# A change to a kernel

A Trainium2 kernel in raw Bass. Each change is traced through the code before it is run; then its result is given, and at the end why.

## The inputs

The reference program's inputs, by name, type and shape:

~~~text
L0_attn_a_x: float32 [4, 1024, 256]
L0_attn_a_w_qkv: float32 [256, 768]
L0_attn_a_w_out: float32 [256, 256]
L0_attn_a_ln_scale: float32 [16]
L0_attn_a_ln_bias: float32 [16]
L0_attn_b_delta: float32 [256, 16, 1]
L0_attn_b_alpha: float32 [256, 16, 1]
L0_attn_b_beta: float32 [256, 16, 1]
L0_attn_b_gamma: float32 [256, 16]
L0_ffn_gate_w: float32 [16, 256]
L0_ffn_w1: float32 [16, 352, 256]
L0_ffn_w2: float32 [16, 256, 176]
L0_ffn_shared_w1: float32 [704, 256]
L0_ffn_shared_w2: float32 [256, 352]
~~~

## The kernel

This version passes the check below. Parts that the changes do not touch are left out, as marked.

~~~python
from contextlib import ExitStack
import numpy as np
import concourse.bass as bass
from concourse import mybir
F32 = mybir.dt.float32
F32R = mybir.dt.float32r
BF16 = mybir.dt.bfloat16
ACT = mybir.ActivationFunctionType
ALU = mybir.AluOpType
AX = mybir.AxisListType
P = 128
B, N, E = 4, 1024, 256
H, D = 16, 16
KE = E // P
NT = N // P
G = 4
NG = NT // G
GT = G * P
H2 = 2 * H
PARTS = 6
KP = PARTS * D
EPS = 1e-5
ONE = 1
NX, TOPK, IH, SH = 16, 6, 176, 352
# ... lines 25 to 27 left out
Q = 4
# ... lines 29 to 31 left out
BLOCKS_MAX = 87
ROUND = 1.5 * 2.0 ** 23
SLOTS = []
def attention(nc, x, w_qkv, w_out, ln_affine, rope, ident_in, x1):
    ctx = ExitStack()
    with ctx:
        def sb(name, shape, dt=F32):
            return ctx.enter_context(nc.sbuf_tensor(name, shape, dt))
        def sem(name):
            return ctx.enter_context(nc.semaphore(name))
        psum = ctx.enter_context(nc.psum_tensor("attn_psum", [P, 8, 512], F32))
        HU = 8
        NU = 2 * B
        VS = D + 1
# ... lines 46 to 52 stand in the diff
        wq_l = sb("wq_l", [P, KE, 3 * E], F32R)
        wo_h = sb("wo_h", [P, KE, E], F32R)
        wo_l = sb("wo_l", [P, KE, E], F32R)
        xa = sb("xa", [P, NT, E])
        xr = sb("xr", [P, 2, 2, E])
        stats = sb("stats", [P, NT, 6])
        mv = sb("mv", [P, NT, 2])
        rstd = sb("rstd", [P, NT])
# ... lines 61 to 66 stand in the diff
        cs = sb("cs", [P, 4, GT])
        sq = sb("sq", [P, 4, GT])
        qt = sb("qt", [P, 2, 4, N], F32R)
        kt = sb("kt", [P, 2, 4, N], F32R)
        v = sb("v", [P, 2, NT * VT + 32 - VS])
        a = sb("a", [P, RA, 2, 512])
        inv = sb("inv", [P, 2, G, Q])
        ot = sb("ot", [P, 512])
# ... lines 75 to 85 stand in the diff
        FILLS = [(i, lo, min(lo + B * N, BLOCKS_MAX * P)) for i in range(3) for lo in range(0, BLOCKS_MAX * P, B * N)]
        s_fill = sem("s_fill")
        s_const = sem("s_const")
        s_ident = sem("s_ident")
        s_wq = sem("s_wq")
        s_made = sem("s_made")
        s_wh = sem("s_wh")
# ... lines 93 to 97 left out
        s_stat = sem("s_stat")
        s_eps = sem("s_eps")
        s_rstd = sem("s_rstd")
        s_xn = sem("s_xn")
        s_t = sem("s_t")
        s_ta = sem("s_ta")
        s_td = sem("s_td")
# ... lines 105 to 113 stand in the diff
        s_a2 = sem("s_a2")
        s_ad1 = sem("s_ad1")
        s_ad = sem("s_ad")
        s_av = sem("s_av")
        s_ot = sem("s_ot")
        s_otT = sem("s_otT")
        s_rec = sem("s_rec")
# ... lines 121 to 131 left out
        NB = len(BLOCKS)
        QUAD = 2 * NB
        ITEMS = 2 * QUAD
        TOTAL = NU * ITEMS
        def item(n):
            return n // ITEMS, n % ITEMS // QUAD, n % QUAD // 2, n % 2
# ... lines 138 to 140 left out
        on_act = lambda n: n % QUAD == 7
# ... lines 142 to 145 left out
        def turns(unit):
            b, odd = unit // 2, unit % 2
            at = {}
            if unit < NU - 1:
                early = 0 if unit < 0 else 4 if unit == 0 else 12
                at |= {("P", i): s - early for i, s in enumerate((2, 3, 9, 10) if odd else (5, 6, 10, 11) if unit == 0 else (0, 2, 8, 9))}
                at |= {("C", i): s - early for i, s in enumerate((6, 7, 13, 14) if odd else (8, 9, 13, 14) if unit == 0 else (4, 6, 12, 13))}
                at |= {("V", 0): (18 if odd else 17) - early}
                at |= {("R", i): s - early for i, s in enumerate((22, 23, 25, 27) if odd else (21, 22, 24, 26))}
            if not odd and b > 0:
                at |= {("AO", i): s for i, s in enumerate((3, 4, 16, 17))}
                at |= {("Y", i): s for i, s in enumerate((7, 8, 20, 21))}
# ... lines 158 to 164 stand in the diff
        ORDER = sorted(((unit, *k) for unit in range(-1, NU + 1) for k in turns(unit)),
                       key=lambda k: ITEMS * k[0] + turns(k[0])[k[1:]])
        TURN = {k: n for n, k in enumerate(ORDER)}
        SLOT = {k: ITEMS * k[0] + turns(k[0])[k[1:]] for k in ORDER}
        def turns_at(n):
            return [k for k in ORDER if SLOT[k] == n]
        LN = {b: 2 if b == 1 else ITEMS * (2 * b - 3) + 8 for b in range(1, B)}
        by_act = lambda k: k[1] in ("C", "V", "VV")
        N_TA = [sum(by_act(k) for k in ORDER[:n]) for n in range(len(ORDER) + 1)]
# ... lines 174 to 180 stand in the diff
            for g in range(NG):
                sp.dma_start(xa[:, G * g:G * g + G, :], x[0, G * g:G * g + G, :, :].rearrange("t p e -> p t e")).then_inc(s_xa[g], 16)
            sp.dma_start(wq_f, w_qkv).then_inc(s_wq, 16)
            sp.dma_start(ident[:], ident_in).then_inc(s_ident, 16)
            sp.dma_start(consts[:], rope).then_inc(s_const, 16)
            for h in range(8):
                sp.dma_start(affine[D * h:D * h + D, :], ln_affine.rearrange("s d -> d s"), allow_slow_non_contiguous=True).then_inc(s_const, 16)
            sp.dma_start(wo_f, w_out).then_inc(s_const, 16)
            def rows_in(b):
                sp.wait_ge(s_t, TURN[2 * b - 4 if b > 1 else -1, "XT", 3] + 1)
                for g in range(NG):
                    sp.dma_start(xa[:, G * g:G * g + G, :], x[b, G * g:G * g + G, :, :].rearrange("t p e -> p t e")).then_inc(s_xa[g], 16)
            def residual_in(b, y):
                m = 2 * b + y // 2
                if m:
                    sp.wait_ge(s_store[y % 2], 16 * m)
                sp.dma_start(xr[:, y % 2], x[b, 2 * y:2 * y + 2, :, :].rearrange("t p e -> p t e")).then_inc(s_xr[y % 2], 16)
            def rows_out(b, y):
# ... lines 199 to 215 stand in the diff
                    rows_in(b + 2 if unit >= 0 else 1)
                finishes = not odd and b > 0
                if finishes:
                    for y in range(2):
                        residual_in(b - 1, y)
                    for y in range(2):
# ... lines 222 to 232 stand in the diff
            for y in range(2):
                sp.wait_ge(s_store[y], 16 * 2 * B)
            sp.wait_ge(s_fill, 16 * len(FILLS))
        @block.gpsimd
        def _(pool):
            pool.memset(v[:], 1.0).then_inc(s_made, 1)
            pool.memset(neg_half[:], -0.5).then_inc(s_made, 1)
            pool.memset(eps[:], EPS).then_inc(s_made, 1)
            pool.memset(head_eps[:], EPS).then_inc(s_made, 1)
            pool.wait_ge(s_made, 4)
            def token_rstd(b, g):
                n = NG * b + g
                pool.wait_ge(s_stat, n + 1)
                r = rstd[:, G * g:G * g + G]
                pool.tensor_tensor(r, mv[:, G * g:G * g + G, 1], eps[:], ALU.add).then_inc(s_eps, 1)
                pool.wait_ge(s_eps, n + 1)
                pool.tensor_tensor(r, r, neg_half[:, 0:G], ALU.pow).then_inc(s_rstd, 1)
            def causal(n):
# ... lines 251 to 253 left out
                if pool_squares(n):
                    pool.wait_ge(s_q1, n + 1)
                    pool.tensor_tensor(d, d, d, ALU.mult).then_inc(s_ad1, 1)
# ... lines 257 to 267 left out
                    causal(n)
                for b, start in LN.items():
                    if n in (start + 5, start + 9):
                        token_rstd(b, (n - start - 5) // 4)
        @block.scalar
        def _(act):
            def qk_columns(w, k, half):
# ... lines 275 to 280 stand in the diff
                    to, of = qk_columns(wq_h, k, half)
                    act.activation(to, of, ACT.Copy).then_inc(s_wh, 1)
            act.activation(wq_h[:, :, 2 * E:], wq_f[:, :, 2 * E:], ACT.Copy).then_inc(s_wh, 1)
            def square(n):
                u = item(n)[2]
                act.wait_ge(s_s, n + 1)
# ... lines 287 to 293 left out
            def keep_output(m):
                act.wait_ge(s_av, (QUAD * (m // 2) + LAST[m % 2] + 1) // 2)
# ... lines 296 to 298 left out
            def high_rows(unit, i):
                act.wait_ge(s_t, TURN[unit, "XT", i] + 1)
                act.activation(xh[:, i // 2, i % 2, :], T(TURN[unit, "XT", i]), ACT.Copy).then_inc(s_xh, 1)
            def high_out(unit, i):
                act.wait_ge(s_t, TURN[unit, "AO", i] + 1)
                act.activation(at_h[:, i % 2, :], T(TURN[unit, "AO", i]), ACT.Copy).then_inc(s_aT, 1)
            def scaled(unit, c):
# ... lines 306 to 321 stand in the diff
                act.wait_ge(s_t, n + 1)
# ... lines 323 to 328 stand in the diff
                    if 0 <= m < 4 * NU and n == QUAD * (m // 2) + LAST[m % 2] + LAG + 1:
                        keep_output(m)
                for unit, kind, i in turns_at(n):
                    if kind == "XT":
                        high_rows(unit, i)
                    if kind == "AO":
# ... lines 335 to 340 left out
                    if kind == "VV":
                        if unit < 0 and i == 0:
                            act.wait_ge(s_made, 4)
                        values_in(unit, i)
                    if kind == "V":
                        if unit < 0:
                            act.wait_ge(s_made, 4)
                        deviation(unit)
                for unit, kind, i in turns_at(n - 3):
                    if kind == "R":
                        high(unit, i)
        @block.vector
        def _(dve):
            def row_stats(b, i):
                if i % G == 0:
                    dve.wait_ge(s_xa[i // G], 16 * b + 16)
                dve.bn_stats(stats[:, i, :], xa[:, i, :]).then_inc(s_st, 1)
            def aggregate(b, g):
                dve.wait_ge(s_st, NT * b + G * g + G)
                dve.memset(pad[:], 0.0)
                for i in range(G * g, G * g + G):
                    last = dve.bn_aggr(mv[:, i, :], stats[:, i, :])
                last.then_inc(s_stat, 1)
            def normalise(b, i):
                if i % G == 0:
                    dve.wait_ge(s_rstd, NG * b + i // G + 1)
                dve.tensor_scalar(xa[:, i, :], xa[:, i, :], mv[:, i, 0:1], rstd[:, i:i + 1],
                                  ALU.subtract, ALU.mult).then_inc(s_xn, 1)
            def square(n):
# ... lines 370 to 373 left out
                dve.tensor_tensor(t, t, t, ALU.mult).then_inc(s_a, 1)
            def norm(m):
                unit, ql, qc = m // 4, m // 2 % 2, m % 2
# ... lines 377 to 379 left out
                dve.reciprocal(r, o[:, :, :, D]).then_inc(s_rec, 1)
                dve.wait_ge(s_rec, m + 1)
                if ql == 0 and unit % 2 == 0 and unit:
                    dve.wait_ge(s_t, TURN[unit, "AO", 2 * qc + 1] + 1)
                lo = Q * D * (2 * (unit % 2) + ql)
                to = ao[:, G * qc:G * qc + G, lo:lo + Q * D].rearrange("p i (h d) -> p i h d", d=D)
                dve.tensor_tensor(to, o[:, :, :, 0:D], r.unsqueeze(3).to_broadcast([P, G, Q, D]),
                                  ALU.mult).then_inc(s_nrm, 1)
            def low_rows(unit, i):
                dve.wait_ge(s_xh, 4 * (unit // 2 + 1) + i + 1)
                dve.tensor_tensor(xl[:, i // 2, i % 2, :], T(TURN[unit, "XT", i]), xh[:, i // 2, i % 2, :].bitcast(F32),
                                  ALU.subtract).then_inc(s_td, 1)
            def low_out(unit, i):
                dve.wait_ge(s_aT, 4 * (unit // 2 - 1) + i + 1)
                dve.tensor_tensor(at_l[:, i % 2, :], T(TURN[unit, "AO", i]), at_h[:, i % 2, :].bitcast(F32),
                                  ALU.subtract).then_inc(s_td, 1)
            def rotate(unit, c):
                n, g = TURN[unit, "P", c], c % 2
# ... lines 398 to 404 stand in the diff
                dve.tensor_tensor(t[:, 0, :], bank, cosines[:, GT * g:GT * g + GT], ALU.mult)
# ... lines 406 to 420 stand in the diff
                dve.wait_ge(s_t, TURN[unit, "Y", y] + 1)
                t = xr[:, y % 2]
                dve.tensor_tensor(t, t, T(TURN[unit, "Y", y]).rearrange("p (t e) -> p t e", e=E), ALU.add).then_inc(s_td, 1)
            for g in range(NG):
                for i in range(G * g, G * g + G):
                    row_stats(0, i)
                aggregate(0, g)
            for i in range(G):
                normalise(0, i)
            dve.wait_ge(s_wh, 5)
            for k in range(KE):
                for half in range(2):
                    to = wq_l[:, k, 0:2 * E].rearrange("p (j a r) -> p j a r", j=4, a=2)[:, :, half, :].rearrange("p j (c d) -> p j c d", d=D)
                    hi = wq_h[:, k, 0:2 * E].bitcast(F32).rearrange("p (j a r) -> p j a r", j=4, a=2)[:, :, half, :].rearrange("p j (c d) -> p j c d", d=D)
                    of = wq_f[:, k, 0:2 * E].rearrange("p (j c a d) -> p j a c d", j=4, a=2, d=D)[:, :, half]
                    dve.tensor_tensor(to, of, hi, ALU.subtract)
            dve.tensor_tensor(wq_l[:, :, 2 * E:], wq_f[:, :, 2 * E:], wq_h[:, :, 2 * E:].bitcast(F32), ALU.subtract).then_inc(s_wl, 1)
            for i in range(G, NT):
                normalise(0, i)
            for n in range(FIRST, END):
                if 0 <= n < TOTAL and not on_act(n):
                    square(n)
                for m in range(2 * n // QUAD - 4, 2 * n // QUAD + 2):
                    if 0 <= m < 4 * NU and n == QUAD * (m // 2) + LAST[m % 2] + LAG + 4:
# ... lines 445 to 452 left out
                for unit, kind, i in turns_at(n):
# ... lines 454 to 461 left out
                    if kind == "R":
                        standard(unit, i)
                    if kind == "Y":
                        residual(unit, i)
                for unit, kind, i in turns_at(n - 4):
                    if kind == "R":
                        low(unit, i)
# ... lines 469 to 471 left out
                if n == 20 - ITEMS:
                    dve.wait_ge(s_wh, 6)
                    dve.tensor_tensor(wo_l[:], wo_f, wo_h[:].bitcast(F32), ALU.subtract).then_inc(s_wl, 1)
        @block.tensor
        def _(pe):
            def bank_free(n):
# ... lines 478 to 481 left out
                else:
                    pe.wait_ge(s_td, N_TD[n - 1])
# ... lines 484 to 490 left out
            def transpose_rows(unit, i):
                b, g, k = unit // 2 + 1, i // 2, i % 2
                n = TURN[unit, "XT", i]
                pe.wait_ge(s_xn, NT * b + G * g + G)
                bank_free(n)
                for t in range(G):
                    last = pe.transpose(T(n)[:, t * P:(t + 1) * P], xa[:, G * g + t, k * P:(k + 1) * P], ident[:])
                last.then_inc(s_t, 1)
            def project(unit, c):
                w, j, g = unit + 1, c // 2, c % 2
                n = TURN[unit, "P", c]
                rows = 2 * (w // 2) - 2 if w >= 2 else -1
                pe.wait_ge(s_td, N_TD[TURN[rows, "XT", 3] + 1])
                bank_free(n)
                lo = j * E + (w % 2) * P
                three(T(n), lambda i, k: (wq_h, wq_l)[i][:, k, lo:lo + P], lambda i, k: (xh, xl)[i][:, g, k, :]).then_inc(s_t, 1)
            def turn(unit, c):
                n = TURN[unit, "C", c]
                pe.wait_ge(s_td, N_TD[TURN[unit, "P", c] + 1])
                bank_free(n)
                t = t_odd if c % 2 else sq[:, 2:4, :]
                pe.matmul(T(n), centre, t[:, 0, :], start=True, stop=False)
                pe.matmul(T(n), turned, t[:, 1, :], start=False, stop=True).then_inc(s_t, 1)
            def variance(unit):
                n = TURN[unit, "V", 0]
                pe.wait_ge(s_ta, N_TA[TURN[unit, "C", 3] + 1])
                bank_free(n)
                for t in range(G):
                    for c in range(4):
# ... lines 520 to 533 stand in the diff
                for t in (2 * i, 2 * i + 1):
                    g, lo = t // G, (t % G) * P
                    last = three(T(n)[:, (t % 2) * E:(t % 2) * E + E], lambda i, k: (xh, xl)[i][:, g, k, lo:lo + P],
                                 lambda i, k: (wq_h, wq_l)[i][:, k, 2 * E:])
                last.then_inc(s_t, 1)
            def transpose_out(unit, i):
                g, k = i // 2, i % 2
                n = TURN[unit, "AO", i]
                pe.wait_ge(s_nrm, 4 * (unit - 1) + 2 + g + 1)
                bank_free(n)
                for t in range(G):
                    last = pe.transpose(T(n)[:, t * P:(t + 1) * P], ao[:, G * g + t, k * P:(k + 1) * P], ident[:])
                last.then_inc(s_t, 1)
            def project_out(unit, y):
                n = TURN[unit, "Y", y]
                pe.wait_ge(s_td, N_TD[TURN[unit, "AO", 2 * (y // 2) + 1] + 1])
                bank_free(n)
                for t in (2 * y, 2 * y + 1):
                    lo = (t % G) * P
                    last = three(T(n)[:, (t % 2) * E:(t % 2) * E + E], lambda i, k: (at_h, at_l)[i][:, k, lo:lo + P],
                                 lambda i, k: (wo_h, wo_l)[i][:, k, :])
# ... lines 555 to 562 stand in the diff
                for j, col, tiles in BLOCKS[u][1]:
                    w = len(tiles) * P
                    for half in range(2):
                        lo = 64 * half
                        last = pe.matmul(S(n)[:, half, col:col + w], kt[lo:lo + 3 * D, unit % 2, c, j * P:(j + 1) * P],
                                         qt[lo:lo + 3 * D, unit % 2, c, tiles[0] * P:tiles[0] * P + w], start=True, stop=True)
                last.then_inc(s_s, 1)
            def values(n):
                unit, ql, u, _ = item(n)
# ... lines 572 to 577 left out
                if n % ITEMS == 1 and unit % 2 == 0:
                    pe.wait_ge(s_ta, N_TA[TURN[2 * b - 1, "VV", 3] + 1])
                if BLOCKS[u][1][0][0] == 0 and 2 * unit + ql > 0:
                    pe.wait_ge(s_nrm, 2 * (2 * unit + ql - 1) + qc + 1)
                for j, col, tiles in BLOCKS[u][1]:
                    w = len(tiles) * P
                    at_ = (tiles[0] - 4 * qc) * P
                    for h in range(Q):
                        lo = j * VT + (HU * (unit % 2) + Q * ql + h) * VS
# ... lines 587 to 590 left out
            def outputs(m):
                pe.wait_ge(s_ot, m + 1)
                for i in range(G):
# ... lines 594 to 596 left out
            for n in range(FIRST, END):
# ... lines 598 to 601 left out
                for m in range(2 * n // QUAD - 4, 2 * n // QUAD + 2):
                    if 0 <= m < 4 * NU and n == QUAD * (m // 2) + LAST[m % 2] + LAG + 4:
                        outputs(m)
                for unit, kind, i in turns_at(n):
# ... lines 606 to 615 left out
                    if kind == "R":
                        spread_out(unit, i)
                    if kind == "VV":
# ... lines 619 to 628 left out
def ffn_schedule(groups, blocks, gate_first, put_off):
    TT = 2 * NT
    group = {q: g for g, tiles in enumerate(groups) for q in tiles}
    alias = {group[q] for q in range(4, NT)}
    COST = {"stat": (0.4, 0.45, 0.3), "choose": (0.4, 0.55), "table": (0.05,), "shift": (0.3,),
            "rows": (0.45, 0.45, 0.45, 0.2), "lag": (0.55, 0.45, 0.45, 0.6, 0.4), "conv": (0.55,), "more": (0.55,)}
# ... lines 635 to 638 left out
    left = [("R", g, i) for g in range(len(groups)) for i in range(blocks[g])]
# ... lines 640 to 649 left out
    def add(ready, rank, *job):
        jobs.append((ready, rank, len(jobs) + len(pos), job))
    def allowed(job):
        kind = job[0]
# ... lines 654 to 666 left out
    def finished(job):
# ... lines 668 to 671 left out
        elif kind == "norm" and key[0] == 0:
            if key[1] + 3 < NT:
                add(t + 4, 0, "stat", 0, key[1] + 3)
        elif kind == "norm" and key[0] == 1:
            add(t + 2, 2, "lag", key[1])
        elif kind == "lag":
            at_act.setdefault(n + 1, []).append(("silu", key[0]))
            add(t + 2.5, 2, "conv", key[0])
        elif kind == "conv":
            add(t, 2, "stat", 2, key[0])
        elif kind == "choose":
            g = group[key[0]]
            if key[0] == groups[g][-1]:
                at_pe.setdefault(n + 1, []).append(("ranks", g))
                add(t + 2, 1, "places", g)
        elif kind == "places":
# ... lines 688 to 690 left out
            add(t + 2, 1, "table", g)
            add(t, 1, "shift", g)
        elif kind == "shift":
            at_act.setdefault(n + 1, []).append(("exp", key[0]))
            add(t + 3, 1, "weights", key[0])
        elif kind == "rows" and key[1] == B - 1 and key[0] < NT:
            add(t, 2, "stat", 1, key[0])
        if kind == "rows" and key[1] == B - 1 and key[0] in put_off:
            add(max(t, shared_at.get(key[0], 1e9) + 5), 2, "more", key[0])
    def sums_from(q):
        before = q - 3
# ... lines 702 to 704 left out
        if before >= 0:
            need.append(pos.get(("norm", 2, before), 1e9) if before < NT else
                        pos.get(("more", before) if before in put_off else ("rows", before, B - 1), 1e9) + 5)
        if q >= 2:
            need.append(pos.get(("conv", q - 2) if q - 2 < NT else ("rows", q - 2, B - 1), 1e9))
# ... lines 710 to 716 left out
    while True:
        item = None
        if n >= 0:
# ... lines 720 to 723 left out
            elif items and items[-1][0] == "L" and items[-1][2] != B - 1:
                item = ("L", items[-1][1], items[-1][2] + 1)
            elif q < TT and pos.get(("norm", 0, q) if q < NT else ("norm", 2, q - NT), 1e9) + 4 <= n:
# ... lines 727 to 730 left out
            elif soon:
                item = soon.pop(0)
            elif left and landed.get(left[0][1], 1e9) + 3 <= t:
# ... lines 734 to 736 left out
            elif not left and len(start) == TT and late:
# ... lines 738 to 740 left out
        else:
            if item is not None:
                if item[0] == "S" and item[3] == 0 and item[1] not in gate_first or item[0] == "L":
                    close_at[item[1]] = n
                if item[0] == "S" and item[2:] == (B - 1, 1):
                    shared_at[item[1]] = n
                    if ("rows", item[1], B - 1) in pos and item[1] in put_off:
# ... lines 748 to 830 left out
def feed_forward(nc, x1, w1, w2, gate, taps_in, ident_in, weights_t, x3, out):
    ctx = ExitStack()
    with ctx:
        def sb(name, shape, dt=F32):
            return ctx.enter_context(nc.sbuf_tensor(name, shape, dt))
        def sem(name):
            return ctx.enter_context(nc.semaphore(name))
# ... lines 838 to 840 left out
        ys = [nc.dram_tensor(f"ys{i}", (BLOCKS_MAX * P, E), F32, kind="Internal").ap() for i in range(3)]
        shared = nc.dram_tensor("ysh", (2, B, NT, P, E), F32, kind="Internal").ap()
# ... lines 843 to 846 left out
        WE = 2 * IH
# ... lines 848 to 871 left out
        before = sb("before", [P, P], F32R)
        ones = sb("ones", [P, P], F32R)
        taps = sb("taps_sb", [P, LAGS, E])
        rows = sb("rows", [P, 24, E])
# ... lines 876 to 878 left out
        NXI, NY = 5, 4
# ... lines 880 to 889 left out
        bias = sb("f_bias", [P, 4, B])
# ... lines 891 to 894 left out
        warm = sb("warm", [P, 2])
# ... lines 896 to 952 left out
        def stored(engine, n):
            for i in range(NY):
                engine.wait_ge(s_ys[i], 16 * len(range(i, OIX[n + 1], NY)))
# ... lines 956 to 960 left out
        EXPERTS = [NX, NX + 1, *range(NX)]
# ... lines 962 to 966 left out
        def _(sp):
# ... lines 968 to 972 left out
            def gate_up_rows(i):
                e, at = EXPERTS[i], 0
                for c, lo, hi in pieces(e * IH, e * IH + IH):
                    of = w1[:, c].rearrange("p (k g f) -> p k g f", k=KE, g=2)[:, :, :, lo:hi]
                    width = WE + NX if e == NX else WE
                    to = (ws[:, 0:KE * width] if e == NX else w[:, min(e, NX), 0:KE * width]).rearrange("p (k n) -> p k n", k=KE)
                    for k in range(KE):
                        sp.dma_start(to[:, k, 0:WE].rearrange("p (g f) -> p g f", g=2)[:, :, at:at + hi - lo],
                                     of[:, k]).then_inc(s_ws if i < 2 else s_w1, 16)
                    at += hi - lo
            def down_rows(i):
                e, to = EXPERTS[i], stage(i)
                if i >= 4:
                    sp.wait_ge(s["wl"], 2 * (i - 3))
                at = 0
                for c, lo, hi in pieces(e * IH, e * IH + P):
                    sp.dma_start(to[at:at + hi - lo, 0], w2[lo:hi, c]).then_inc(s_stage[i % 4], 16)
                    at += hi - lo
                for first in (16, 80):
                    at = first
                    for c, lo, hi in pieces(e * IH + P, e * IH + IH):
                        sp.dma_start(to[at:at + hi - lo, 1], w2[lo:hi, c]).then_inc(s_stage[i % 4], 16)
# ... lines 995 to 1003 left out
            def block_out(n):
                m = OIX[n]
                sp.wait_ge(s["y"], m + 1)
                if is_r(n):
# ... lines 1008 to 1010 left out
                    to = ys[g % 3][i * P:i * P + P, :]
                else:
                    _, q, b, _ = items[n]
                    to = shared[q // NT, b, q % NT]
                sp.dma_start(to, yo[:, m % NY]).then_inc(s_ys[m % NY], 16)
# ... lines 1016 to 1081 left out
        def _(pool):
# ... lines 1083 to 1090 left out
            pool.memset(warm[:], 0.0).then_inc(s["made"], 1)
# ... lines 1092 to 1099 left out
            def root(which, q):
# ... lines 1101 to 1103 left out
                pool.tensor_tensor(r, mv[:, k % 4, :, 1], eps[:], ALU.add).then_inc(s["eps"], 1)
                pool.tensor_tensor(minus, zero[:], mv[:, k % 4, :, 0], ALU.subtract).then_inc(s["minus"], 1)
# ... lines 1106 to 1109 left out
                pool.tensor_tensor(minus, minus, r, ALU.mult).then_inc(s["root"], 1)
            def scatter(q, b):
# ... lines 1112 to 1116 left out
                for k in range(TOPK):
                    at = idx[:, g % 3, local(q, b), k:k + 1]
                    pool.indirect_dma_start(xs[g % 3][0:NBK[g] * P, :], bass.IndirectOffsetOnAxis(at, 0), xn(q)[:, b, :],
                                            None).then_inc(s_sc[g], 16)
            def gather(q, b):
# ... lines 1122 to 1129 left out
                for k in range(TOPK):
                    at = idx[:, g % 3, local(q, b), k:k + 1]
                    pool.indirect_dma_start(rowset(q, b)[:, k, :], None, ys[g % 3][0:NBK[g] * P, :],
                                            bass.IndirectOffsetOnAxis(at, 0)).then_inc(s_rows[j % 4], 16)
# ... lines 1134 to 1141 left out
        def _(act):
            def high(n):
                i = XIX(n)
                act.wait_ge(s["t"], i + 1)
                if i >= 3:
                    act.wait_ge(s["g"], USERS[i - 3] + 1)
                act.activation(xt[:, i % 3], XT, ACT.Copy).then_inc(s["x"], 1)
# ... lines 1149 to 1183 left out
            def norm(which, q, part):
                k, of = ROOT[which, q], acc[:, (q if which == 0 else NT + q) % 3]
                to = xn(q if which == 0 else NT + q)
# ... lines 1187 to 1194 left out
                if part and which != 1:
                    act.wait_ge(s["norm"], B * k + B)
                    act.activation(warm[:, 1:2], warm[:, 1:2], ACT.Copy).then_inc(s["xn"], 1)
            def split(i):
                act.wait_ge(s_stage[i % 4], LANDED[i])
                to = w2_of(EXPERTS[i])
                act.activation(to[:, 0:E], stage(i)[:, 0], ACT.Copy).then_inc(s["wh"], 1)
                act.activation(to[:, 2 * E:3 * E], stage(i)[:, 1], ACT.Copy).then_inc(s["wh"], 1)
# ... lines 1203 to 1206 left out
            act.activation(ones[:], tri, ACT.Identity, scale=0.0, bias=1.0).then_inc(s["taps_a"], 1)
# ... lines 1208 to 1232 left out
        def _(dve):
# ... lines 1234 to 1258 left out
            def split(i):
                to = w2_of(EXPERTS[i])
                dve.wait_ge(s["wh"], 2 * i + 2)
                dve.tensor_tensor(to[:, E:2 * E], stage(i)[:, 0], to[:, 0:E].bitcast(F32), ALU.subtract).then_inc(s["wl"], 1)
                rem = to[64:P, 2 * E:3 * E]
                dve.tensor_tensor(rem, stage(i)[64:P, 1], rem.bitcast(F32), ALU.subtract).then_inc(s["wl"], 1)
            def summed(which, q):
                return acc[:, (q if which == 0 else NT + q) % 3]
            def stat(which, q, part):
                k, of = ROOT[which, q], summed(which, q)
# ... lines 1269 to 1284 left out
            def product(n):
# ... lines 1286 to 1292 left out
                if full(n):
# ... lines 1294 to 1296 left out
                    t, to = sg[:, f % 2], ac[:, f % 2]
                    dve.tensor_tensor(to[:, IH:240], t[:, 112:IH], u[:, IH + 112:2 * IH], ALU.mult)
                    dve.tensor_tensor(to[:, 0:IH], t, u[:, IH:2 * IH], ALU.mult).then_inc(s["m"], 1)
            def low_act(n):
                f = FIX[n]
                dve.wait_ge(s["ah"], f + 1)
                dve.tensor_tensor(al[:, f % 2], AT(f), ah[:, f % 2].bitcast(F32), ALU.subtract).then_inc(s["al"], 1)
# ... lines 1304 to 1319 left out
            def places(g, part):
                nb = B * len(GROUPS[g])
                to = slot[:, 0:nb]
                if part == 0:
# ... lines 1324 to 1327 left out
                    for i, step in enumerate((1, 2, 4, 8)):
                        of, to_ = cnt[:, i % 2], cnt[:, 1 - i % 2]
# ... lines 1330 to 1343 left out
                else:
# ... lines 1345 to 1347 left out
                    dve.tensor_scalar(idx[:, g % 3, 0:nb], slots[:, 0:nb], -1.0, None, ALU.add).then_inc(s["idx"], 1)
            def shift(g, part):
# ... lines 1350 to 1352 left out
                dve.tensor_tensor(t, t, mx[:, 0:nb].unsqueeze(2).to_broadcast([P, nb, NX]), ALU.subtract).then_inc(s["sm"], 1)
# ... lines 1354 to 1376 left out
            def add_rows(q, b, part):
# ... lines 1378 to 1385 left out
                if part == 3:
                    dve.tensor_tensor(sums[0], sums[0], sums[1], ALU.add).then_inc(s["sum1"], 1)
# ... lines 1388 to 1395 left out
            def add_shared(q, part):
# ... lines 1397 to 1399 left out
                dve.tensor_tensor(t, t, ysh[:, q % 2], ALU.add).then_inc(s["more"], 1)
            def lag_sum(q, part):
                y, z = xn(q + NT), ysh[:, q % 2]
                over = lambda m, count: taps[:, m].unsqueeze(1).to_broadcast([P, count, E])
                if part == 0:
                    dve.wait_ge(s["norm"], B * ROOT[1, q] + B)
                    dve.wait_ge(s["taps_a"], 5)
                    link(dve.tensor_tensor(z, y, over(0, B), ALU.mult))
                elif part == 1:
                    link(dve.tensor_tensor(lag[:], y[:, 0:3], over(1, 3), ALU.mult))
                elif part == 2:
                    link(dve.tensor_tensor(z[:, 1:], z[:, 1:], lag[:], ALU.add))
                else:
                    m, count = (2, 2) if part == 3 else (3, 1)
                    t = lag[:, 0:count]
                    link(dve.tensor_tensor(t, y[:, 0:count], over(m, count), ALU.mult))
                    last = dve.tensor_tensor(z[:, m:], z[:, m:], t, ALU.add)
                    if part == 3:
# ... lines 1418 to 1420 left out
            def add_convolution(q, part):
                dve.wait_ge(s["silu"], q + 1)
                t = acc[:, (NT + q) % 3]
                dve.tensor_tensor(t, t, ysh[:, q % 2], ALU.add).then_inc(s["sum3"], 1)
            tap_columns()
            done = 0
            for n in range(FIRST, END):
# ... lines 1428 to 1434 left out
                for what, *key in at_dve.get(n, ()):
                    if what == "stat":
                        stat(*key)
                    elif what == "choose":
                        choose(*key)
                    elif what == "places":
                        places(*key)
                    elif what == "table":
                        table_out(*key)
                    elif what == "shift":
                        shift(*key)
                    elif what == "weights":
                        weights(*key)
                    elif what == "rows":
                        add_rows(*key)
                    elif what == "lag":
                        lag_sum(*key)
                    elif what == "more":
# ... lines 1453 to 1456 left out
        def _(pe):
# ... lines 1458 to 1466 left out
            def transpose_rows(n):
# ... lines 1468 to 1470 left out
                if is_r(n):
                    r = RIX[n]
                    pe.wait_ge(s_xi[r % NXI], 16 * (r // NXI + 1))
                    of = xin[:, r % NXI]
                else:
                    q, b = items[n][1:3]
                    pe.wait_ge(s["xn"], q + 1)
                    of = xn(q)[:, b]
                for k in range(KE):
                    last = pe.transpose(XT[:, k * P:(k + 1) * P], of[:, k * P:(k + 1) * P], ident[:])
                last.then_inc(s["t"], 1)
            def gate_up(n):
# ... lines 1483 to 1494 left out
                if is_r(n):
# ... lines 1496 to 1501 left out
                    of = lambda k: w[:, bass.ds(expert[n], 1), k * WE:(k + 1) * WE].rearrange("p o n -> p (o n)")
                    wide = WE
                else:
# ... lines 1505 to 1507 left out
                    of = lambda k: w1_of(e, k)[:, 0:wide]
                    wide = WE + NX if gates(n) else WE
                for k in range(KE):
                    last = pe.matmul(GU(n)[:, 0:wide], x[:, k * P:(k + 1) * P], of(k), start=k == 0, stop=k == KE - 1)
                last.then_inc(s["g"], 1)
            def transpose_act(n):
# ... lines 1514 to 1517 left out
                for lo, at in ((0, 0), (112, P)):
                    last = pe.transpose(AT(f)[:, at:at + P], ac[:, f % 2, lo:lo + P], ident[:])
                last.then_inc(s["a"], 1)
            def down(n):
# ... lines 1522 to 1530 left out
                if is_r(n):
                    of = lambda i: wd[:, bass.ds(expert[n], 1), i * E:i * E + E].rearrange("p o n -> p (o n)")
                else:
                    of = lambda i: w2_of(NX + items[n][3])[:, i * E:i * E + E]
                h, l = ah[:, f % 2], al[:, f % 2]
                terms = ((h, 0, 0), (h, 0, 1), (l, 0, 0), (h, 1, 2), (l, 1, 2))
                for j, (a, part, i) in enumerate(terms):
                    last = pe.matmul(Y(m), a[:, part * P:part * P + P], of(i), start=opens and j == 0,
                                     stop=closes(n) and j == len(terms) - 1, skip_group_check=True)
                last.then_inc(s["d"], 1)
            def ranks(g):
# ... lines 1542 to 1546 left out
                of = mask[:, g % 2, 0:nb].rearrange("p b e -> p (b e)")
                pe.matmul(RANK(nb), before[:], of, start=True, stop=nb == 1, skip_group_check=True)
                for d in range(1, nb):
                    pe.matmul(RANK(nb)[:, d * NX:], ones[:], of[:, 0:(nb - d) * NX], start=False, stop=d == nb - 1, skip_group_check=True)
                for b in range(nb):
                    last = pe.matmul(COUNT, ones[:], of[:, b * NX:(b + 1) * NX], start=b == 0, stop=b == nb - 1, skip_group_check=True)
# ... lines 1553 to 1573 left out
def rope_table():
    inv = (1.0 / np.float32(10000.0) ** (np.arange(0, D, 2, dtype=np.float32) / np.float32(D))).astype(np.float32)
    t = np.arange(N, dtype=np.float32)[:, None] * inv[None, :]
    d = np.arange(P) % D
    head = 2 * (np.arange(P) % 64 // D) + np.arange(P) // 64
    same = head[:, None] == head[None, :]
    centre = np.eye(P) - same / D
    turn = np.zeros((P, P))
    for p in range(P):
        if d[p] < D // 2:
            turn[p, p + D // 2] = -1.0
        else:
            turn[p, p - D // 2] = 1.0
    means = np.zeros((P, G, 32))
    spread = np.zeros((4, 32, G, P))
    for i in range(G):
        for h in range(8):
# ... lines 1591 to 1597 stand in the diff
           L0_ffn_w1, L0_ffn_w2, L0_ffn_shared_w1, L0_ffn_shared_w2):
    import concourse.bacc as bacc
    from concourse.bass_utils import run_bass_kernel_spmd
    def blocks(w):
        return w.reshape(-1, P, w.shape[-1]).transpose(1, 0, 2)
    pad = FC * P - FM * P - SH
    w1 = np.asarray(L0_ffn_w1).reshape(NX, 2, IH, E)
    sw1 = np.asarray(L0_ffn_shared_w1).reshape(2, SH, E)
    both = [np.concatenate([w1[:, g].reshape(NX * IH, E), sw1[g], np.zeros((pad, E), np.float32)]) for g in range(2)]
    w1s = np.stack(both).reshape(2, FC, P, KE, P).transpose(4, 1, 3, 0, 2).reshape(P, FC, KE * 2 * P)
    w2s = np.concatenate([np.asarray(L0_ffn_w2).transpose(0, 2, 1).reshape(NX * IH, E),
                          np.asarray(L0_ffn_shared_w2).T, np.zeros((pad, E), np.float32)])
    gate = np.concatenate([*np.asarray(L0_ffn_gate_w).T.reshape(KE, P, NX), np.zeros((P, P - NX), np.float32)], 1)
    taps = np.stack([np.asarray(a).reshape(KE, P, 16) for a in
                     (L0_attn_b_delta, L0_attn_b_alpha, L0_attn_b_beta, L0_attn_b_gamma)])
    arrays = {
        "x": np.asarray(L0_attn_a_x).reshape(B, NT, P, E),
        "w_qkv": blocks(np.asarray(L0_attn_a_w_qkv)),
        "w_out": blocks(np.asarray(L0_attn_a_w_out)),
        "ln_affine": np.stack([np.asarray(L0_attn_a_ln_scale), np.asarray(L0_attn_a_ln_bias)]),
        "rope": rope_table(),
        "ident": np.eye(P, dtype=np.float32),
# ... lines 1620 to 1622 left out
        "taps": taps.transpose(2, 0, 1, 3).reshape(P, 4 * KE * 16),
    }
    arrays = {n: np.ascontiguousarray(a) for n, a in arrays.items()}
    nc = bacc.Bacc("TRN2", target_bir_lowering=False, num_devices=1)
    t = {n: nc.dram_tensor(n, a.shape, mybir.dt.from_np(a.dtype), kind="ExternalInput").ap() for n, a in arrays.items()}
    x1 = nc.dram_tensor("x1", (B, NT, P, E), F32, kind="Internal").ap()
    weights_t = nc.dram_tensor("weights_t", (NX, B * P), F32, kind="Internal").ap()
    x3 = nc.dram_tensor("x3", (B, NT, P, E), F32, kind="Internal").ap()
    out = nc.dram_tensor("out", (B, NT, P, E), F32, kind="ExternalOutput").ap()
# ... lines 1632 to 1634 left out
    return r.results[0]["out"].reshape(B, N, E)
~~~

## The check

Each version is built for the chip and then run in the instruction-level simulator with its race detector on. The run must end, and the outputs must be finite and agree with the reference within bounds. A version can fail by a data race, a semaphore race, a deadlock, NaN or inf, wrong values, a read of memory that it has not written, or a refusal by the build. The simulator fills memory that was never written with NaN and refuses most reads of bytes that still belong to an earlier tile.

## Change 1, to the kernel above

~~~diff
--- before.py
+++ after.py
@@ -46,7 +46,7 @@
         VT = H * VS
         RA, LAG = 8, 6
         ident = sb("a_ident", [P, P])
-        consts = sb("rope_sb", [P, 2 * N + 2 * P + G * 32 + G * P])
+        consts = sb("rope_sb", [P, 2 * N + 2 * P + G * 32 + G * P + 4])
         affine = sb("affine", [P, 2])
         neg_half = sb("neg_half", [P, G])
         wq_h = sb("wq_h", [P, KE, 3 * E], F32R)
@@ -61,6 +61,7 @@
         pad = sb("pad", [P, 1])
         eps = sb("eps", [P, G])
         head_eps = sb("head_eps", [P, 1])
+        warm = sb("a_warm", [P, 1])
         xh = sb("xh", [P, NG, KE, GT], F32R)
         xl = sb("xl", [P, NG, KE, GT], F32R)
         t_odd = sb("t_odd", [P, 2, GT])
@@ -75,11 +76,12 @@
         ao = sb("ao", [P, NT, E])
         at_h = sb("at_h", [P, KE, GT], F32R)
         at_l = sb("at_l", [P, KE, GT], F32R)
-        rec = t_odd[:, 0, 0:P]
+        rec, apart = t_odd[:, 0, 0:P], t_odd[:, 1, :]
         cosines, sines = consts[:, 0:N], consts[:, N:2 * N]
         centre, turned = consts[:, 2 * N:2 * N + P], consts[:, 2 * N + P:2 * N + 2 * P]
         means = consts[:, 2 * N + 2 * P:2 * N + 2 * P + G * 32].rearrange("p (i m) -> p i m", i=G)
-        spread = consts[:, 2 * N + 2 * P + G * 32:].rearrange("p (i m) -> p i m", i=G)
+        spread = consts[:, 2 * N + 2 * P + G * 32:2 * N + 2 * P + G * 32 + G * P].rearrange("p (i m) -> p i m", i=G)
+        quarter = consts[:, 2 * N + 2 * P + G * 32 + G * P:]
         wq_f = a[:].rearrange("p r h n -> p (r h n)")[:, 0:KE * 3 * E].rearrange("p (k n) -> p k n", k=KE)
         wo_f = ot[:].rearrange("p (k n) -> p k n", k=KE)
         SLOTS[:] = [nc.dram_tensor(f"xs{i}", (BLOCKS_MAX * P, E), F32, kind="Internal").ap() for i in range(3)]
@@ -105,9 +107,12 @@
         s_xh = sem("s_xh")
         s_aT = sem("s_aT")
         s_r = sem("s_r")
+        s_inv = sem("s_inv")
         s_hi = sem("s_hi")
         s_lo = sem("s_lo")
-        s_qk = sem("s_qk")
+        by_head = nc.dram_tensor("by_head", (2, 2, 2, P, N), F32, kind="Internal").ap()
+        s_qk, s_put = sem("s_qk"), sem("s_put")
+        s_first = [sem("s_first0"), sem("s_first1")]
         s_s = sem("s_s")
         s_q1 = sem("s_q1")
         s_a = sem("s_a")
@@ -158,7 +163,7 @@
             if not odd and b < B - 1:
                 at |= {("XT", i): s for i, s in enumerate((23, 25, 27, 28))}
             if odd and b < B - 1:
-                at |= {("VV", i): s for i, s in enumerate((12, 16, 20, 29) if unit < 0 else (18, 21, 24, 26))}
+                at |= {("VV", i): s for i, s in enumerate((12, 16, 20, 34) if unit < 0 else (18, 21, 24, 26))}
             if unit < 0:
                 at |= {("XT", i): i - 4 for i in range(4)}
             return at
@@ -174,7 +179,15 @@
         N_TD = [n - N_TA[n] for n in range(len(ORDER) + 1)]
         T = lambda n: psum[:, 6 + n % 2, :]
         FIRST, END = -ITEMS - 4, TOTAL + 30
-        DMAS = 2 * 3 * 4 * 2
+        DMAS = 2 * 3 * 2
+        def place_first(engine, j):
+            high = sq[:, 2 * j:2 * j + 2, :].rearrange("p c n -> p (c n)")
+            low = cs[:, 2 * j:2 * j + 2, :].rearrange("p c n -> p (c n)")
+            for c in range(4):
+                for part, rows in enumerate(((high, high, low), (high, low, high))[j]):
+                    for half in range(2):
+                        engine.dma_start((qt, kt)[j][64 * half + D * part:64 * half + D * part + D, 0, c, :].bitcast(F32),
+                                         rows[64 * half + D * c:64 * half + D * c + D, :]).then_inc(s_first[c // 2], 16)
         block = ctx.enter_context(nc.Block())
         @block.sync
         def _(sp):
@@ -199,17 +212,21 @@
                 sp.wait_ge(s_td, N_TD[TURN[2 * b + 2, "Y", y] + 1])
                 sp.dma_start(x1[b, 2 * y:2 * y + 2, :, :].rearrange("t p e -> p t e"), xr[:, y % 2]).then_inc(s_store[y % 2], 16)
             def place(w, j):
-                sp.wait_ge(s_lo, 4 * w + 2 * j + 2)
+                sp.wait_ge(s_lo, 4 * w + 4)
                 if w >= 2:
                     sp.wait_ge(s_s, ITEMS * (w - 1))
                 high = sq[:, 2 * j:2 * j + 2, :].rearrange("p c n -> p (c n)")
                 low = cs[:, 2 * j:2 * j + 2, :].rearrange("p c n -> p (c n)")
                 to = (qt, kt)[j]
-                for part, rows in enumerate(((high, high, low), (high, low, high))[j]):
-                    for c in range(4):
-                        for half in range(2):
-                            sp.dma_start(to[64 * half + D * part:64 * half + D * part + D, w % 2, c, :].bitcast(F32),
-                                         rows[64 * half + D * c:64 * half + D * c + D, :]).then_inc(s_qk, 16)
+                if w >= 3:
+                    sp.wait_ge(s_qk, 16 * DMAS * (w - 2))
+                for part, rows in enumerate((high, low)):
+                    sp.dma_start(by_head[w % 2, j, part], rows).then_inc(s_put, 16)
+                sp.wait_ge(s_put, 16 * (4 * w + 2 * j - 2))
+                for part, of in enumerate(((0, 0, 1), (0, 1, 0))[j]):
+                    for half in range(2):
+                        sp.dma_start(to[64 * half + D * part:64 * half + D * part + D, w % 2].bitcast(F32),
+                                     by_head[w % 2, j, of, 64 * half:64 * half + 64, :].rearrange("(c d) n -> d c n", d=D)).then_inc(s_qk, 16)
             for unit in range(-1, NU + 1):
                 b, odd = unit // 2, unit % 2
                 if odd and b < B - 2:
@@ -222,11 +239,12 @@
                         rows_out(b - 1, y)
                     for y in range(2, 4):
                         residual_in(b - 1, y)
-                if unit < NU - 1:
+                if unit < 0:
+                    sp.wait_ge(s_lo, 4)
+                    place_first(sp, 0)
+                elif unit < NU - 1:
                     for j in range(2):
                         place(unit + 1, j)
-                for i, lo, hi in FILLS[2 * unit:2 * unit + 2] if unit >= 0 else ():
-                    sp.dma_start(SLOTS[i][lo:hi, :], x.rearrange("b t p e -> (b t p) e")[0:hi - lo, :]).then_inc(s_fill, 16)
                 if finishes:
                     for y in range(2, 4):
                         rows_out(b - 1, y)
@@ -275,6 +293,8 @@
                 to = w[:, k, 0:2 * E].rearrange("p (j a r) -> p j a r", j=4, a=2)[:, :, half, :].rearrange("p j (c d) -> p j c d", d=D)
                 of = wq_f[:, k, 0:2 * E].rearrange("p (j c a d) -> p j a c d", j=4, a=2, d=D)[:, :, half]
                 return to, of
+            act.wait_ge(s_made, 4)
+            act.activation(warm[:], head_eps[:], ACT.Sqrt)
             act.wait_ge(s_wq, 16)
             for k in range(KE):
                 for half in range(2):
@@ -306,16 +326,21 @@
                 n = TURN[unit, "C", c]
                 act.wait_ge(s_t, n + 1)
                 if c == 0 and unit >= 0:
-                    act.wait_ge(s_qk, 16 * DMAS * (unit + 1))
+                    if unit:
+                        act.wait_ge(s_put, 16 * 4 * unit)
+                    else:
+                        for quad in s_first:
+                            act.wait_ge(quad, 16 * 2 * 3 * 2 * 2)
                 act.activation(cs[:, c, :], T(n), ACT.Identity, scale=affine[:, 0:1])
                 act.activation(sq[:, c, :], T(n), ACT.Square).then_inc(s_ta, 1)
             def deviation(unit):
                 n = TURN[unit, "V", 0]
                 act.wait_ge(s_t, n + 1)
                 act.activation(rec, T(n)[:, 0:P], ACT.Sqrt, bias=head_eps[:]).then_inc(s_ta, 1)
-            def high(unit, c):
-                act.wait_ge(s_td, N_TD[TURN[unit, "R", c] + 1])
-                act.activation(sq[:, c, :].bitcast(F32R), cs[:, c, :], ACT.Identity, bias=affine[:, 1:2]).then_inc(s_hi, 1)
+            def high(unit, t):
+                act.wait_ge(s_td, N_TD[TURN[unit, "R", t] + 1])
+                act.activation(sq[:, :, t * P:(t + 1) * P].bitcast(F32R), cs[:, :, t * P:(t + 1) * P], ACT.Identity,
+                               bias=affine[:, 1:2]).then_inc(s_hi, 1)
             def values_in(unit, i):
                 n = TURN[unit, "VV", i]
                 b = unit // 2 + 1
@@ -323,6 +348,9 @@
                 to = v[:, b % 2, 2 * i * VT:2 * i * VT + 2 * VT].rearrange("p (h d) -> p h d", d=VS)[:, :, 0:D]
                 act.activation(to, T(n).rearrange("p (h d) -> p h d", d=D), ACT.Copy).then_inc(s_ta, 1)
             for n in range(FIRST, END):
+                if n == 32 - ITEMS:
+                    act.wait_ge(s_lo, 4)
+                    place_first(act, 1)
                 if 0 <= n < TOTAL:
                     square(n)
                 for m in range(2 * n // QUAD - 4, 2 * n // QUAD + 2):
@@ -398,7 +426,11 @@
                 if c:
                     n = max(n, TURN[unit, "C", c - 2]) if c >= 2 else n
                 elif unit >= 0:
-                    dve.wait_ge(s_qk, 16 * DMAS * (unit + 1))
+                    if unit:
+                        dve.wait_ge(s_put, 16 * 4 * unit)
+                    else:
+                        for quad in s_first:
+                            dve.wait_ge(quad, 16 * 2 * 3 * 2 * 2)
                 dve.wait_ge(s_t, n + 1)
                 t = t_odd if c % 2 else sq[:, 2:4, :]
                 bank = T(TURN[unit, "P", c])
@@ -406,15 +438,20 @@
                 dve.tensor_tensor(t[:, 1, :], bank, sines[:, GT * g:GT * g + GT], ALU.mult).then_inc(s_td, 1)
             def invert(unit):
                 dve.wait_ge(s_ta, N_TA[TURN[unit, "V", 0] + 1])
-                dve.reciprocal(rec, rec).then_inc(s_r, 1)
-            def standard(unit, c):
-                n = TURN[unit, "R", c]
+                dve.reciprocal(rec, rec).then_inc(s_inv, 1)
+                dve.wait_ge(s_inv, unit + 2)
+                dve.tensor_tensor(apart.rearrange("p (c n) -> p c n", c=4), rec.unsqueeze(1).to_broadcast([P, 4, P]),
+                                  quarter.unsqueeze(2).to_broadcast([P, 4, P]), ALU.mult).then_inc(s_r, 1)
+            def standard(unit, t):
+                n = TURN[unit, "R", t]
                 dve.wait_ge(s_t, n + 1)
-                dve.tensor_tensor(cs[:, c, :], cs[:, c, :], T(n), ALU.mult).then_inc(s_td, 1)
-            def low(unit, c):
-                dve.wait_ge(s_hi, 4 * (unit + 1) + c + 1)
-                dve.scalar_tensor_tensor(out=cs[:, c, :].bitcast(F32R), in0=cs[:, c, :], scalar=affine[:, 1:2],
-                                         in1=sq[:, c, :], op0=ALU.add, op1=ALU.subtract).then_inc(s_lo, 1)
+                of = cs[:, :, t * P:(t + 1) * P]
+                dve.tensor_tensor(of, of, T(n).rearrange("p (c n) -> p c n", c=4), ALU.mult).then_inc(s_td, 1)
+            def low(unit, t):
+                dve.wait_ge(s_hi, 4 * (unit + 1) + t + 1)
+                of = cs[:, :, t * P:(t + 1) * P]
+                dve.scalar_tensor_tensor(out=of.bitcast(F32R), in0=of, scalar=affine[:, 1:2],
+                                         in1=sq[:, :, t * P:(t + 1) * P], op0=ALU.add, op1=ALU.subtract).then_inc(s_lo, 1)
             def residual(unit, y):
                 b = unit // 2 - 1
                 dve.wait_ge(s_xr[y % 2], 16 * (2 * b + y // 2 + 1))
@@ -520,14 +557,11 @@
                         last = pe.matmul(T(n)[32 * c:32 * c + 32, 0:P], means[:, t, :], sq[:, c, t * P:(t + 1) * P],
                                          start=t == 0, stop=t == G - 1, skip_group_check=True)
                 last.then_inc(s_t, 1)
-            def spread_out(unit, c):
-                n = TURN[unit, "R", c]
+            def spread_out(unit, t):
+                n = TURN[unit, "R", t]
                 pe.wait_ge(s_r, unit + 2)
                 bank_free(n)
-                for t in range(G):
-                    last = pe.matmul(T(n)[:, t * P:(t + 1) * P], spread[32 * c:32 * c + 32, t, :], rec[32 * c:32 * c + 32, :],
-                                     start=True, stop=True)
-                last.then_inc(s_t, 1)
+                pe.matmul(T(n), spread[:, t, :], apart, start=True, stop=True).then_inc(s_t, 1)
             def project_values(unit, i):
                 n = TURN[unit, "VV", i]
                 bank_free(n)
@@ -555,8 +589,10 @@
                 last.then_inc(s_t, 1)
             def scores(n):
                 unit, ql, u, pair = item(n)
-                if n % ITEMS == 0:
-                    pe.wait_ge(s_qk, 16 * DMAS * (unit + 1))
+                if unit == 0 and n % QUAD == 0:
+                    pe.wait_ge(s_first[ql], 16 * 2 * 3 * 2 * 2)
+                elif n % ITEMS == 0:
+                    pe.wait_ge(s_qk, 16 * DMAS * unit)
                 if n >= 2:
                     pe.wait_ge(s_q1, n - 1)
                 c = 2 * ql + pair
@@ -1591,7 +1627,7 @@
             means[:, i, 8 * i + h] = (head == h) / D
             spread[:, 8 * i + h, i, :] = head == h
     parts = [np.cos(t)[:, d % (D // 2)].T, np.sin(t)[:, d % (D // 2)].T, centre.T, (centre @ turn).T,
-             means.reshape(P, G * 32), spread.reshape(P, G * P)]
+             means.reshape(P, G * 32), spread.reshape(P, G * P), np.arange(P)[:, None] // 32 == np.arange(4)]
     return np.ascontiguousarray(np.concatenate(parts, 1)).astype(np.float32)
 def kernel(L0_attn_a_x, L0_attn_a_w_qkv, L0_attn_a_w_out, L0_attn_a_ln_scale, L0_attn_a_ln_bias,
            L0_attn_b_delta, L0_attn_b_alpha, L0_attn_b_beta, L0_attn_b_gamma, L0_ffn_gate_w,
~~~

### Trace

1. Hunks in order.
 - `consts` gains 4 columns; `warm` is new, `[P, 1]`.
 - `apart` names `t_odd[:, 1, :]`; `spread` gets an end; `quarter` names the last 4 columns of `consts`.
 - New semaphores `s_inv`, `s_put`, `s_first[0..1]`, and a DRAM tensor `by_head`.
 - Slot of `("VV", 3)` for unit -1 goes from 29 to 34.
 - `DMAS` goes from 48 to 12; `place_first` is new.
 - `place` goes through `by_head` and waits on `s_lo`, `s_qk` and `s_put`.
 - SP main loop: unit -1 calls `place_first(sp, 0)`, and the loop over `FILLS` is removed.
 - ACT: warm-up `Sqrt`, changed waits in `scaled`, `high` by token tile, `place_first(act, 1)` at n = 32 - ITEMS.
 - DVE: changed waits in `rotate`; `invert`, `standard` and `low` altered.
 - PE: `spread_out` is one matmul; `scores` has new waits.
 - `rope_table` gains the quarter columns.

2. Constants. `quarter` starts at 2N + 2P + G·32 + G·P, and `parts` appends a `[128, 4]` mask after spread, so widths agree. The single DMA `sp.dma_start(consts[:], rope)` fills all of it. `np.arange(P)[:, None] // 32 == np.arange(4)` becomes 0/1 in fp32. The added columns and `warm` hold 20 bytes per partition.

3. Does the single matmul give the old result? Old: quad c used rows 32c..32c+31 of `spread` and `rec`. New: `apart[p, c, n] = rec[p, n] * (p // 32 == c)`, and `pe.matmul(T(n), spread[:, t, :], apart)` sums all 128 rows. For column group c only rows 32c..32c+31 survive. Output is 512 fp32, one bank. `standard` views the bank as (c, n) against `cs[:, :, t*P:(t+1)*P]`, matching. All rows of `rec` are finite, since means has 32 columns per quad and the bias is EPS.

4. Is `rec` read too early in `invert`? The reciprocal increments `s_inv`, and `dve.wait_ge(s_inv, unit + 2)` follows: unit -1 gives 1, unit 6 gives 8. The product increments `s_r`, on which `spread_out` waits with unit + 2. `apart` overwrites `t_odd[:, 1, :]`, last read by turn C3; V follows C3 on PE, and `s_ta` for V is awaited first. That overwrite is ordered.

5. Warm-up on ACT: `head_eps` is written by the fourth Pool memset, and `act.wait_ge(s_made, 4)` needs all four. `warm` is written there and not read in the printed lines.

6. `place_first`. Per j: 4 c × 3 parts × 2 halves = 24 DMAs, 12 to each `s_first[c // 2]`. Both j give 24 DMAs, 384 counts. Each wait asks 16·2·3·2·2 = 384, the full total, so no partial set from SP or ACT can meet it. Both issuers wait `s_lo` ≥ 4 first, the fourth `low` of unit -1. `scores` at unit 0 waits `s_first[ql]` for c = 2ql + pair. Unit 0's `scaled` and `rotate` wait both before overwriting `cs` and `sq`. Closed.

7. ACT position: unit -1 has R at slots 22, 23, 25, 27; `high` runs 3 later (30 at last), `low` 4 later (31). ACT's wait sits at the start of n = 32 - ITEMS, after its own `high` at 30. No cycle there.

8. `place(w, j)` for w = 1: `s_lo` ≥ 8; two puts with j = 0 give `s_put` 32, the wait asks 16·(4+0-2) = 32; j = 1 asks 64. At w = 7, j = 1: 16·28 = 448, and seven units × 64 = 448. Six loads per j, 12 per unit, match `DMAS = 12`; `scores` asks 192·unit: unit 1 asks 192, unit 7 asks 1344. Equal to the totals.

9. Could a later unit's loads meet an earlier wait on `s_qk`? `place(2)` needs `s_lo` ≥ 12, the end of turn unit 1, whose R matmuls stand in slots 10..15 of that unit, after `scores(ITEMS)` on PE with its wait for 192. The same chain holds for higher w. `by_head[w % 2]` is rewritten at w = 3 only after `s_qk` ≥ 192, the loads of w = 1. `cs` and `sq` are released by `s_put` ≥ 64·unit, and nothing later reads them for placement.

10. Shift of `("VV", 3)` to 34: PE, ACT and DVE all follow `ORDER`, recomputed from the slots. The lines defining `BLOCKS` are left out, so ITEMS has no printed number. The counts `N_TA` follow the order by construction.

11. Removed block. The old SP loop held `for i, lo, hi in FILLS[2 * unit:2 * unit + 2] if unit >= 0 else ():` with a DMA `.then_inc(s_fill, 16)`. `FILLS` has 3 tensors × range(0, 11136, 4096), that is 3 pieces each, 9 in all. Units 0..4 issued 2+2+2+2+1 = 9, giving 144.

12. Is the wait gone too? The end of the SP program still has `sp.wait_ge(s_fill, 16 * len(FILLS))`, below the hunk and unchanged. It asks 144. Does any added line increment `s_fill`? The added DMAs increment `s_first`, `s_put` and `s_qk` only. `place_first(act, 1)` brings no fill. The definition of `FILLS` and `s_fill = sem("s_fill")` stay.

13. Could an unprinted line supply the count? Unprinted lines are unchanged, and the removed DMAs already supplied exactly 144. Nothing shown suggests a second source. `s_fill` stays 0, SP never passes the wait, its block never ends, and `feed_forward` is not reached.

14. A second consequence lies behind the hang: rows of `xs0..2` that no scatter writes would be unwritten DRAM when blocks are loaded. It cannot be met before the hang.

15. Weighing: the new placement path closes by its counts, and the single matmul is equivalent. The retained wait for 144 on a semaphore with no remaining increment is certain on every schedule. The forecast is a hang at the end of the attention block on the SP queue.

Verdict before the run: it deadlocks (chance of passing: 3 in 100).

### Result

The version deadlocked.

~~~text
DeadlockException: Deadlock detected!
simulate(): machine quiescent with 5 timeline(s) still parked — deadlock:
  Core 0: SP is stuck at I-7306 (UnconditionalBranch, just after kernel.py:213): s_fill (Sem100) is 0 and must be >= 144. Nothing found on this core adds to it.
  Core 0: DVE is stuck at I-7316 (EventSemaphore, just before kernel.py:1281): barrier_Pool_Activation_PE_DVE_SP_release (Sem97) is 0 and must be >= 1. PL I-7321 (EventSemaphore, just before kernel.py:1119) would add 4, but comes 1 instruction after I-7320, where PL is stuck; 1 more instruction would add to it.
  Core 0: ACT is stuck at I-7312 (EventSemaphore, just before kernel.py:1240): barrier_Pool_Activation_PE_DVE_SP_release (Sem97) is 0 and must be >= 1. PL I-7321 (EventSemaphore, just before kernel.py:1119) would add 4, but comes 1 instruction after I-7320, where PL is stuck; 1 more instruction would add to it.
  Core 0: PL is stuck at I-7320 (EventSemaphore, just before kernel.py:1119): barrier_Pool_Activation_PE_DVE_SP_gather (Sem96) is 3 and must be >= 4. SP I-7317 (Drain, just before kernel.py:1008) would add 1, but comes 1 instruction after I-7306, where SP is stuck; 4 more instructions would add to it.
  Core 0: PE is stuck at I-7314 (EventSemaphore, just before kernel.py:1500): barrier_Pool_Activation_PE_DVE_SP_release (Sem97) is 0 and must be >= 1. PL I-7321 (EventSemaphore, just before kernel.py:1119) would add 4, but comes 1 instruction after I-7320, where PL is stuck; 1 more instruction would add to it.
~~~

## Trying a fix

Steps 11 and 12 already found this. The message has SP parked on `s_fill` at 0, needing 144, which is `16 * len(FILLS)` for nine pieces. Restoring the nine fills meets the wait and also gives the `SLOTS` tensors finite rows, so dropping the wait alone would not do.

~~~diff
--- before.py
+++ after.py
@@ -246,4 +246,6 @@
                     for j in range(2):
                         place(unit + 1, j)
+                for i, lo, hi in FILLS[2 * unit:2 * unit + 2] if unit >= 0 else ():
+                    sp.dma_start(SLOTS[i][lo:hi, :], x.rearrange("b t p e -> (b t p) e")[0:hi - lo, :]).then_inc(s_fill, 16)
                 if finishes:
                     for y in range(2, 4):
~~~

Units 0 to 4 issue 2, 2, 2, 2 and 1 fills, so `s_fill` reaches exactly 144. The fills read `x` and write `SLOTS`, which no other printed line of the attention block touches, and they add no wait. SP had already come to its final wait, and the other engines to the barrier, so the new placement counts close. What remains is a wrong value from the new `by_head` layout or the single matmul, or a fault in the second block; both layouts recount correctly. Chance of passing: 89 in 100.

The patched version passed the check.

The patched version passed, so the restored increments meet SP's last wait, and the placement and the single matmul give values within bounds; it was not run on a chip. It cures the fault and gives up only the removal of the fills from SP's queue.

## Why change 1 failed

The rule comes from the code and the message: a wait for a count needs increments that reach its threshold. Before the change, the loop over `FILLS` and the wait at the end of the SP program held it together, with nine DMAs of 16 each. A chip would hang too (not run), since the Trainium skill's page on debugging hangs names unsatisfiable semaphore waits as a cause of kernel hangs.

The trace in hindsight. The verdict was right. Steps 11 and 12 decided it and hold. The other counts recompute as well: 24 DMAs and 384 counts on each `s_first`, 448 on `s_put` at w = 7, and 192 per unit on `s_qk`, 1344 at unit 7. Step 13 argued past left-out lines, and the message confirms it with "Nothing found on this core adds to it". Step 10 could not number `ITEMS`. The patched version keeps all the new placement code and passes, so steps 3 to 10 hid no fault that the check finds; that settles nothing about the chip. Step 14's unwritten `xs` rows, which are also the try's ground against dropping the wait, rest on unprinted reads and were not tested alone; the patched version writes those rows again.

To carry over. When a change moves, rewrites or removes instructions that increment semaphores, list every semaphore that the removed lines incremented and check each remaining wait on it against the increments still in the code, including waits at the end of the program outside the hunk.
